# A change to a kernel

A Trainium2 kernel in raw Bass. Each change is traced through the code before it is run; then its result is given, and at the end why.

## The inputs

From the reference program:

~~~python
kernel_name = 'mk_adj_ffn_d1_adj_r2_9b5b9e'
~~~

The reference program's inputs, by name, type and shape:

~~~text
x: float32 [64, 128, 256]
adj: float32 [128, 128]
L0_gnn_w3_w: float32 [256, 512]
L0_gnn_w3_b: float32 [256]
L0_gnn_u3_w: float32 [256, 256]
L0_gnn_u3_b: float32 [256]
L0_gnn_w4_w: float32 [256, 512]
L0_gnn_w4_b: float32 [256]
L0_gnn_w5_w: float32 [256, 512]
L0_gnn_w5_b: float32 [256]
L0_gnn_u5_w: float32 [256, 256]
L0_gnn_u5_b: float32 [256]
L0_ffn_W_fc1: float32 [512, 256]
L0_ffn_b_fc1: float32 [512]
L0_ffn_W_in: float32 [2048, 512]
L0_ffn_conv_w: float32 [1024, 4]
L0_ffn_conv_b: float32 [1024]
L0_ffn_W_xproj: float32 [64, 1024]
L0_ffn_W_dt: float32 [1024, 32]
L0_ffn_b_dt: float32 [1024]
L0_ffn_A_log: float32 [1024, 16]
L0_ffn_D: float32 [1024]
L0_ffn_W_out: float32 [512, 1024]
L0_ffn_W_fc2: float32 [256, 512]
L0_ffn_b_fc2: float32 [256]
~~~

## The kernel

This version passes the check below. Parts that the changes do not touch are left out, as marked.

~~~python
from collections import namedtuple
from contextlib import ExitStack
import concourse.bass as bass
from concourse import mybir
F32 = mybir.dt.float32
BF16 = mybir.dt.bfloat16
ALU = mybir.AluOpType
ACT = mybir.ActivationFunctionType
P = 128
B, L, D = 64, 128, 256
DM, DI, NS, DR = 512, 1024, 16, 32
TAPS = 4
GB = 2
G = B // GB
W = GB * L
F = D // P
M4 = DM // P
C = DI // P
Q = 4
NQ = NS // Q
STEPS = C * NQ
ROUNDS = 3
EPS = 1e-5
CAP = 30.0
GU = 2 + 5 * ROUNDS
PU_X, PU_DT, PU_B, PU_C = C, C + 1, C + 1 + C // 2, C + 1 + C // 2 + NS // 2
PU = PU_C + NS // 2
AT_T0, AT_ROUND, ROUND_STEPS = 2, 3, 8
AT_X1, AT_NORM2, AT_TX = 27, 29, 30
AT_U = 4
AT_X = AT_U + C + 3
AT_DT = AT_X + 2
AT_MIN = AT_DT + C // 2 + 1
AT_EXP, AT_MAX, AT_DU0 = AT_MIN + 1, AT_MIN + 3, AT_MIN + 4
AT_C = STEPS - 1
AT_B = AT_C - NQ
AT_SAVE = 8
AT_GATE7, AT_OUT, AT_ADD = 2, 3, 5
COLS = {}
_n = 0
for _name, _width in (("w3b", F), ("u3b", F), ("w4b", F), ("w5b", F), ("u5b", F), ("bfc1", M4),
# ... lines 42 to 44 left out
NCOLS = _n
Group = namedtuple("Group", "n half par")
def stage_group(j, h, lag):
    par = (h - lag) % 2
    g = Group(2 * j + (h - lag), j + (h - lag - par) // 2, par)
    return None if isinstance(g.n, int) and not 0 <= g.n < G else g
def bodies(eng, body):
    def one(j, h):
        body(*(stage_group(j, h, lag) for lag in range(4)))
    for i in range(4):
        one(i // 2, i % 2)
    with eng.Fori(2, G // 2) as j:
        one(j, 0)
        one(j, 1)
    for i in range(G, G + 3):
        one(i // 2, i % 2)
def wait(eng, sem, value):
    if not isinstance(value, int) or value > 0:
        eng.wait_ge(sem, value)
def build(nc, x, adjT, w3T, w4T, w5T, u3T, u5T, fc1, winT, wxT, wdtT, wout, fc2T, bfc2, cols, out):
    ctx = ExitStack()
    with ctx:
        def sb(name, shape, dt=F32):
            return ctx.enter_context(nc.sbuf_tensor(name, shape, dt))
        def ps(name, shape, dt=F32):
            return ctx.enter_context(nc.psum_tensor(name, shape, dt))
        def sem(name):
            return ctx.enter_context(nc.semaphore(name))
        adj_sb = sb("adj_sb", [P, L])
        w3s = sb("w3s", [P, F, D])
        w43 = sb("w43", [P, F, D])
        w5s = sb("w5s", [P, F, D])
        u3 = sb("u3", [P, F, D])
        u5h = sb("u5h", [P, F, D])
# ... lines 79 to 81 left out
        wf = sb("wf", [P, C, D])
        sel = sb("sel", [96, 2 * NS, P], BF16)
        ident = sb("ident", [P, P])
        par = sb("par", [P, NCOLS])
# ... lines 86 to 97 left out
        h_tok = sb("h_tok", [P, GB, D])
        hT = sb("hT", [P, F, W])
        a_sb = sb("a_sb", [P, F, W])
        tz = sb("tz", [P, F, W])
        tr = sb("tr", [P, F, W])
        hv = sb("hv", [P, F, W])
        x1 = sb("x1", [P, GB, D])
        x1b = sb("x1b", [P, 2, GB, D])
        xnT = sb("xnT", [P, F, W])
# ... lines 107 to 112 left out
        sz2 = sb("sz2", [P, 2, C, W])
        delta = sb("delta", [P, 2, C, W])
        sp = sb("sp", [P, C, W])
# ... lines 116 to 125 left out
        yp = ps("yp", [P, 2, 2, W])
        gb = ps("gb", [P, 2, W])
# ... lines 128 to 144 left out
        rstd_done = sem("rstd_done")
        normed = sem("normed")
        gnn_mm = sem("gnn_mm")
        gnn_read = sem("gnn_read")
# ... lines 149 to 153 left out
        proj_mm = sem("proj_mm")
        proj_read = sem("proj_read")
        conv_step = sem("conv_step")
        uth_done = sem("uth_done")
        u2_done = sem("u2_done")
# ... lines 159 to 167 left out
        delta_done = sem("delta_done")
# ... lines 169 to 175 left out
        summed = sem("summed")
        y_read = sem("y_read")
        y_gated = sem("y_gated")
        out_mm = sem("out_mm")
        out_added = sem("out_added")
        block = ctx.enter_context(nc.Block())
        LOADS = [(adj_sb[:, :], adjT), (par[:, :], cols),
# ... lines 183 to 194 left out
        N_LOAD = 16 * len(LOADS)
        N_CONST = 7
        N_PREP = 16
        N_WIN = F * (2 * DI // 512)
        N_WF = C // 2
        N_FUSED = N_WIN + N_WF + 1
        def col(name, i=0, n=1):
            a = COLS[name][0] + i
            return par[:, a:a + n]
# ... lines 204 to 206 left out
        def _(sp_eng):
            for dst, src in LOADS:
                sp_eng.dma_start(dst, src).then_inc(s_load, 16)
            def body(gn, pr, sc, tl):
                if gn:
                    wait(sp_eng, gnn_read, GU * gn.n - 2 * GU + GU - 1)
                    sp_eng.dma_start(xin[:, gn.par, :, :], x_v[gn.n]).then_inc(x_landed[gn.par], 16)
                if tl:
                    wait(sp_eng, out_added, tl.n + 1)
                    sp_eng.dma_start(out_v[tl.n], x1b[:, tl.par, :, :]).then_inc(out_stored, 16)
            bodies(sp_eng, body)
            sp_eng.wait_ge(out_stored, 16 * G)
        @block.tensor
        def _(pe):
# ... lines 221 to 249 left out
            last.then_inc(s_fused, 1)
            pe.wait_ge(s_kept, N_FUSED)
            pe.wait_ge(s_const, N_CONST)
            pe.wait_ge(s_prep, N_PREP)
            def gates(pairs, first):
                for fo in range(F):
                    for i, (w, t) in enumerate(pairs):
                        for fi in range(F):
                            last = mm(gb[:, fo, :], w[:, fi, fo * P:(fo + 1) * P], t[:, fi, :],
                                      start=(first and fo == 0 and i == 0 and fi == 0),
                                      stop=(i == len(pairs) - 1 and fi == F - 1), skip_group_check=True)
                return last
            def gnn(g, n):
                def bank(use):
                    wait(pe, gnn_read, GU * g.n + use)
                if n == AT_T0:
                    pe.wait_ge(normed, 2 * g.n + 1)
                    bank(0)
                    for b in range(GB):
                        for f in range(F):
                            last = nc.tensor.transpose(gb[:, f, b * L:(b + 1) * L],
                                                       h_tok[:, b, f * P:(f + 1) * P], ident[:, :])
                    last.then_inc(gnn_mm, 1)
                k, at = divmod(n - AT_ROUND, ROUND_STEPS)
                if 0 <= k < ROUNDS:
                    if at == 0:
                        bank(1 + 5 * k)
                        for f in range(F):
                            for b in range(GB):
                                last = mm(gb[:, f, b * L:(b + 1) * L], h_tok[:, b, f * P:(f + 1) * P],
                                          adj_sb[:, :], start=True, stop=True, skip_group_check=True)
                        last.then_inc(gnn_mm, 1)
                    if at == 1:
                        bank(2 + 5 * k)
                        gates([(w3s, a_sb), (u3, hT)], True).then_inc(gnn_mm, 1)
                    if at == 2:
                        bank(3 + 5 * k)
                        gates([(w43, a_sb)], False).then_inc(gnn_mm, 1)
                    if at == 4:
                        bank(4 + 5 * k)
                        pe.wait_ge(rh_done, ROUNDS * g.n + k + 1)
                        gates([(w5s, a_sb), (u5h, tr)], True).then_inc(gnn_mm, 1)
                    if at == 7:
                        bank(5 + 5 * k)
                        pe.wait_ge(h_new, ROUNDS * g.n + k + 1)
                        gt = gb[:, :, :].rearrange("p a w -> p (a w)")
                        for b in range(GB):
                            for f in range(F):
                                last = nc.tensor.transpose(gt[:, b * D + f * P:b * D + (f + 1) * P],
                                                           hT[:, f, b * L:(b + 1) * L], ident[:, :])
                        last.then_inc(gnn_mm, 1)
                if n == AT_TX:
                    pe.wait_ge(normed, 2 * g.n + 2)
                    bank(GU - 1)
                    for b in range(GB):
                        for f in range(F):
                            last = nc.tensor.transpose(gb[:, f, b * L:(b + 1) * L],
                                                       h_tok[:, b, f * P:(f + 1) * P], ident[:, :])
                    last.then_inc(gnn_mm, 1)
            def proj_bank(g, use):
                wait(pe, proj_read, PU * g.n + use)
            def proj(g, n):
                p, z = divmod(n - AT_U, 2)
                if 0 <= p < C // 2:
                    if n == AT_U:
                        pe.wait_ge(gnn_read, GU * g.n + GU)
                    proj_bank(g, 2 * p + z)
                    for i in range(2):
                        e = (z * C + 2 * p + i) * P
                        for f in range(F):
                            last = mm(pb[:, i, :], win[:, f, e:e + P], xnT[:, f, :],
                                      start=(i == 0 and f == 0), stop=(f == F - 1), skip_group_check=True)
                    last.then_inc(proj_mm, 1)
                if n == AT_X:
                    pe.wait_ge(u2_done, C // 2 * g.n + C // 2)
                    proj_bank(g, PU_X)
                    for c in range(C):
                        last = mm(pb[0:2 * NS + DR, 0, :], wx[:, c, :], u2[:, g.par, c, :],
                                  start=(c == 0), stop=(c == C - 1))
                    last.then_inc(proj_mm, 1)
                p = n - AT_DT
                if 0 <= p < C // 2:
                    pe.wait_ge(dt_done, g.n + 1)
                    proj_bank(g, PU_DT + p)
                    for i in range(2):
                        c = 2 * p + i
                        last = mm(pb[:, i, :], wdt[:, c * P:(c + 1) * P], dt_sb[:, :],
                                  start=(i == 0), stop=True, skip_group_check=True)
                    last.then_inc(proj_mm, 1)
# ... lines 339 to 344 left out
            def rows(sc, pr, n, r):
                if pr and AT_B <= n < AT_C:
                    if n == AT_B and r == 0:
                        pe.wait_ge(split_done, pr.n + 1)
                    spread(pr, PU_B, 0, n - AT_B, r)
                if pr and n == AT_C:
                    spread(pr, PU_C, NS, 0, r)
                if sc and n < NQ - 1:
                    spread(sc, PU_C, NS, n + 1, r)
            def state_sum(g, m):
                c, q = divmod(m, NQ)
                if q == 0:
                    wait(pe, y_read, C * g.n + c - 1)
                    if c == 1:
                        wait(pe, out_added, g.n)
                src = hs if m % 2 else hc
                pe.wait_ge(hc_odd if m % 2 else hc_even, STEPS // 2 * g.n + m // 2 + 1)
                for s in range(Q):
                    last = mm(yp[:, c % 2, 0, :], ident[:, :], src[:, m // 2 % 2, s, :],
                              start=(q == 0 and s == 0), stop=(q == NQ - 1 and s == Q - 1))
                last.then_inc(summed, 1)
            def body(gn, pr, sc, tl):
                for n in range(STEPS):
                    rows(sc, pr, n, 0)
                    if n < 2 and tl:
                        state_sum(tl, STEPS - 2 + n)
                    if n >= 2 and sc:
                        state_sum(sc, n - 2)
                    rows(sc, pr, n, 1)
                    if gn:
                        gnn(gn, n)
                    if pr:
                        proj(pr, n)
                    if n == AT_OUT and tl:
                        pe.wait_ge(y_gated, C * tl.n + C)
                        for b in range(GB):
                            for c in range(C):
                                last = mm(yp[:, 1, b, :], sz2[:, tl.par, c, b * L:(b + 1) * L], wf[:, c, :],
                                          start=(b == 0 and c == 0), stop=(c == C - 1), skip_group_check=True)
                        last.then_inc(out_mm, 1)
            bodies(pe, body)
        @block.scalar
        def _(act):
# ... lines 388 to 406 left out
            def gnn(g, n):
                def filled(use):
                    act.wait_ge(gnn_mm, GU * g.n + use + 1)
                def gate(dst, bias, scale):
                    for fo in range(F):
                        last = fn(dst[:, fo, :], gb[:, fo, :], ACT.Tanh, bias=bias[:, fo:fo + 1], scale=scale)
                    last.then_inc(gnn_read, 1)
                if n == AT_T0:
                    filled(0)
                    fn(hT[:, :, :], gb[:, :, :], ACT.Copy).then_inc(gnn_read, 1)
                k, at = divmod(n - AT_ROUND, ROUND_STEPS)
                if 0 <= k < ROUNDS:
                    if at == 0:
                        filled(1 + 5 * k)
                        fn(a_sb[:, :, :], gb[:, :, :], ACT.Copy).then_inc(gnn_read, 1)
                    if at == 1:
                        filled(2 + 5 * k)
                        gate(tz, bz, 0.5)
                    if at == 2:
                        filled(3 + 5 * k)
                        gate(tr, br, 0.5)
                    if at == 4:
                        filled(4 + 5 * k)
                        gate(hv, bv, 1.0)
                    if at == 7 and k < ROUNDS - 1:
                        filled(5 + 5 * k)
                        fn(h_tok[:, :, :].rearrange("p b d -> p (b d)"),
                           gb[:, :, :].rearrange("p a w -> p (a w)"), ACT.Copy).then_inc(gnn_read, 1)
                if n == AT_TX:
                    filled(GU - 1)
                    fn(xnT[:, :, :], gb[:, :, :], ACT.Copy).then_inc(gnn_read, 1)
            def filled(g, use):
                act.wait_ge(proj_mm, PU * g.n + use + 1)
            def proj(g, n):
                p, odd = divmod(n - AT_U - 1, 2)
                if 0 <= p < C // 2 and not odd:
                    s = p % 2
                    wait(act, u2_done, C // 2 * g.n + p - 1)
                    filled(g, 2 * p)
                    for i in range(2):
                        c = 2 * p + i
                        fn(upad[:, s, i, :, TAPS - 1:TAPS - 1 + L],
                           pb[:, i, :].rearrange("p (b l) -> p b l", b=GB), ACT.Identity, bias=cu[:, c:c + 1])
                        last = fn(cv[:, s, i, :], pb[:, i, :], ACT.Identity, bias=wcu[:, c:c + 1],
                                  scale=col("convw", c * TAPS + TAPS - 1))
                    last.then_inc(proj_read, 1)
                if 0 <= p < C // 2 and odd:
                    wait(act, sz_done, C // 2 * g.n + p)
                    filled(g, 2 * p + 1)
                    for i in range(2):
                        c = 2 * p + i
                        last = fn(zb[:, i, :], pb[:, i, :], ACT.Identity, bias=cu[:, C + c:C + c + 1])
                    last.then_inc(proj_read, 1)
                    act.wait_ge(proj_read, PU * g.n + 2 * p + 2)
                    fn(zth[:, :, :], zb[:, :, :], ACT.Tanh, scale=0.5).then_inc(zth_done, 1)
                p, odd = divmod(n - AT_U - 3, 2)
                if 0 <= p < C // 2 and not odd:
                    act.wait_ge(conv_step, 3 * C * g.n + 6 * p + 6)
                    wait(act, u2_done, C // 2 * g.n + p)
                    fn(uth[:, :, :], cv[:, p % 2, :, :], ACT.Tanh, scale=0.5).then_inc(uth_done, 1)
                if n == AT_X + 1:
                    filled(g, PU_X)
                    fn(dt_sb[:, :], pb[2 * NS:2 * NS + DR, 0, :], ACT.Copy).then_inc(dt_done, 1)
                    fn(split[0:2 * NS, :], pb[0:2 * NS, 0, :], ACT.Copy).then_inc(hi_done, 1)
                if n == AT_X + 2:
                    act.wait_ge(proj_read, PU * g.n + PU_X + 1)
                    fn(split[2 * NS:4 * NS, :], rest[:, :], ACT.Copy)
                    fn(mid[:, :], rest[:, :], ACT.Copy).then_inc(mid_done, 1)
                p = n - AT_DT - 1
                if 0 <= p < C // 2:
                    filled(g, PU_DT + p)
                    for i in range(2):
                        c = 2 * p + i
                        last = fn(delta[:, g.par, c, :], pb[:, i, :], ACT.Identity, bias=col("bdt", c))
                    last.then_inc(proj_read, 1)
                if n == AT_EXP:
                    act.wait_ge(sp_min, g.n + 1)
                    fn(sp[:, :, :], sp[:, :, :], ACT.Exp).then_inc(sp_exp, 1)
                    act.wait_ge(sp_exp, g.n + 1)
                    fn(sp[:, :, :], sp[:, :, :], ACT.Ln, bias=1.0).then_inc(sp_ln, 1)
            def rows(sc, pr, n, r):
                if pr and AT_B <= n < AT_C:
                    q = n - AT_B
                    if r == 0:
                        wait(act, dbu_done, STEPS * pr.n - NQ + q + 1)
                    keep(pr, PU_B, 0, q, r)
                if pr and n == AT_C:
                    c_rows(pr, 0, r)
                if sc and n < NQ - 1:
                    c_rows(sc, n + 1, r)
            def c_rows(g, q, r):
                if r == 0:
                    wait(act, hc_odd if q % 2 else hc_even, STEPS // 2 * g.n - NQ // 2 + q // 2 + 1)
                keep(g, PU_C, 1, q, r)
# ... lines 501 to 503 left out
                fn(bc[:, which, s:s + 2, :], pb[:, :, :], ACT.Copy).then_inc(proj_read, 1)
            def decay(g, n):
                c, q = divmod(n, NQ)
                if n == 0:
                    act.wait_ge(delta_done, g.n + 1)
                if n % 2:
                    wait(act, scanned, STEPS * g.n + n - 1)
                else:
                    wait(act, dA_free, STEPS // 2 * g.n + n // 2)
                src = delta[:, g.par, c, :].rearrange("p (b l) -> p b l", b=GB)[:, :, 1:L]
                for i in range(Q):
                    last = fn(dA[:, n % 2, i, :, 1:L], src, ACT.Exp, scale=col("alog", c * NS + Q * q + i))
                last.then_inc(dA_done, 1)
            def body(gn, pr, sc, tl):
                for n in range(STEPS):
                    if n:
                        rows(sc, pr, n - 1, 1)
                    elif sc:
                        c_rows(sc, 0, 1)
                    if gn and n:
                        gnn(gn, n - 1)
                    if sc and n < STEPS - 1:
                        decay(sc, n + 1)
                    if pr and n == STEPS - 1:
                        decay(pr, 0)
                    if pr:
                        proj(pr, n)
                    rows(sc, pr, n, 0)
            bodies(act, body)
        @block.vector
        def _(dve):
# ... lines 535 to 574 left out
            def normalise(dst, src):
                for b in range(GB):
                    last = nc.vector.tensor_scalar(dst[:, b, :], src[:, b, :], mv[:, b, 0:1], rstd[:, b:b + 1],
                                                   ALU.subtract, ALU.mult)
                last.then_inc(normed, 1)
            def gnn(g, n):
                if n == 0:
                    dve.wait_ge(x_landed[g.par], 16 * g.half + 16)
                    norm_stats(xin[:, g.par, :, :], 2 * g.n + 1)
                if n == AT_T0:
                    dve.wait_ge(rstd_done, 2 * g.n + 1)
                    wait(dve, gnn_read, GU * g.n)
                    normalise(h_tok, xin[:, g.par, :, :])
                k, at = divmod(n - AT_ROUND, ROUND_STEPS)
                if 0 <= k < ROUNDS:
                    if at == 3:
                        dve.wait_ge(gnn_read, GU * g.n + 4 + 5 * k)
                        stt(tr[:, :, :], tr[:, :, :], 1.0, hT[:, :, :], ALU.add, ALU.mult).then_inc(rh_done, 1)
                    if at == 6:
                        dve.wait_ge(diff_done, ROUNDS * g.n + k + 1)
                        stt(hv[:, :, :], tz[:, :, :], 1.0, hv[:, :, :], ALU.add, ALU.mult).then_inc(gated, 1)
                        dve.wait_ge(gated, ROUNDS * g.n + k + 1)
                        stt(hT[:, :, :], hv[:, :, :], 0.5, hT[:, :, :], ALU.mult, ALU.add).then_inc(h_new, 1)
                if n == AT_X1:
                    dve.wait_ge(gnn_mm, GU * g.n + GU - 1)
                    wait(dve, x1_saved, g.n)
                    tt(x1[:, :, :].rearrange("p b d -> p (b d)"), gb[:, :, :].rearrange("p a w -> p (a w)"),
                       xin[:, g.par, :, :].rearrange("p b d -> p (b d)"), ALU.add).then_inc(gnn_read, 1)
                    dve.wait_ge(gnn_read, GU * g.n + GU - 1)
                    norm_stats(x1, 2 * g.n + 2)
                if n == AT_NORM2:
                    dve.wait_ge(rstd_done, 2 * g.n + 2)
                    normalise(h_tok, x1)
            def proj(g, n):
                p, odd = divmod(n - AT_U - 2, 2)
                if 0 <= p < C // 2 and not odd:
                    s = p % 2
                    dve.wait_ge(proj_read, PU * g.n + 2 * p + 1)
                    for k in range(TAPS - 1):
                        for i in range(2):
                            c = 2 * p + i
                            if k:
                                dve.wait_ge(conv_step, 3 * C * g.n + 6 * p + 2 * k - 1 + i)
                            acc = cv[:, s, i, :].rearrange("p (b l) -> p b l", b=GB)
                            stt(acc, upad[:, s, i, :, k:k + L], col("convw", c * TAPS + k), acc,
                                ALU.mult, ALU.add).then_inc(conv_step, 1)
                p, odd = divmod(n - AT_U - 3, 2)
                if 0 <= p < C // 2 and not odd:
                    dve.wait_ge(zth_done, C // 2 * g.n + p + 1)
                    if p == 0:
                        wait(dve, out_mm, g.n - 1)
                    stt(sz2[:, g.par, 2 * p:2 * p + 2, :], zth[:, :, :], 1.0, zb[:, :, :], ALU.add, ALU.mult)\
                        .then_inc(sz_done, 1)
                if 0 <= p < C // 2 and odd:
                    dve.wait_ge(uth_done, C // 2 * g.n + p + 1)
                    stt(u2[:, g.par, 2 * p:2 * p + 2, :], uth[:, :, :], 1.0, cv[:, p % 2, :, :],
                        ALU.add, ALU.mult).then_inc(u2_done, 1)
                if n == AT_X + 2:
                    dve.wait_ge(hi_done, g.n + 1)
                    tt(rest[:, :], pb[0:2 * NS, 0, :], split[0:2 * NS, :], ALU.subtract).then_inc(proj_read, 1)
                if n == AT_X + 3:
                    dve.wait_ge(mid_done, g.n + 1)
                    tt(split[4 * NS:6 * NS, :], rest[:, :], mid[:, :], ALU.subtract).then_inc(split_done, 1)
                if n == AT_MIN:
                    dve.wait_ge(proj_read, PU * g.n + PU_B)
                    nc.vector.tensor_scalar(sp[:, :, :], delta[:, g.par, :, :], CAP, None, ALU.min)\
                        .then_inc(sp_min, 1)
                if n == AT_MAX:
                    dve.wait_ge(sp_ln, g.n + 1)
                    tt(delta[:, g.par, :, :], delta[:, g.par, :, :], sp[:, :, :], ALU.max).then_inc(delta_done, 1)
                if n == AT_DU0:
                    dve.wait_ge(delta_done, g.n + 1)
                    wait(dve, dbu_done, STEPS * g.n - NQ)
                    input_scale(g, 0)
            def input_scale(g, c):
                tt(du[:, c % 2, :], delta[:, g.par, c, :], u2[:, g.par, c, :], ALU.mult).then_inc(du_done, 1)
# ... lines 651 to 661 left out
            def times_c(g, n):
                c, q = divmod(n, NQ)
                dve.wait_ge(scanned, STEPS * g.n + n + 1)
                if c == 0:
                    dve.wait_ge(proj_read, PU * g.n + PU_C + Q // 2 * (q + 1))
                wait(dve, summed, STEPS * g.n + n - 3)
                tt(hc[:, n // 2 % 2, :, :].rearrange("p s w -> p (s w)"),
                   dA[:, 0, :, :, :].rearrange("p s b l -> p (s b l)"),
                   bc[:, 1, Q * q:Q * q + Q, :].rearrange("p s w -> p (s w)"), ALU.mult).then_inc(hc_even, 1)
            def first_zeros(g, n):
                dve.wait_ge(hc_even, STEPS // 2 * g.n + n // 2 + 1)
                nc.vector.memset(dA[:, 0, :, :, :].rearrange("p s b l -> p (s b) l")[:, :, 0:1], 0.0)\
                    .then_inc(dA_free, 1)
            def gate_y(g, c):
                dve.wait_ge(summed, STEPS * g.n + NQ * (c + 1))
                y = u2[:, g.par, c, :]
                stt(y, y, col("dskip", c), yp[:, c % 2, 0, :], ALU.mult, ALU.add)\
                    .then_inc(y_read, 1)
                dve.wait_ge(y_read, C * g.n + c + 1)
                tt(sz2[:, g.par, c, :], y, sz2[:, g.par, c, :], ALU.mult).then_inc(y_gated, 1)
            def body(gn, pr, sc, tl):
                for n in range(STEPS):
                    if sc:
                        scan(sc, n)
                    if gn:
                        gnn(gn, n)
                    if sc and n % 2 == 0:
                        times_c(sc, n)
                    if sc and n % NQ == 1 and n // NQ < C - 1:
                        c = n // NQ + 1
                        if c >= 2:
                            dve.wait_ge(dbu_done, STEPS * sc.n + NQ * (c - 1))
                        input_scale(sc, c)
                    if sc and n >= NQ + 3 and n % NQ == 3:
                        gate_y(sc, n // NQ - 1)
                    if tl and n == AT_GATE7:
                        gate_y(tl, C - 1)
                    if tl and n == AT_ADD:
                        dve.wait_ge(out_mm, tl.n + 1)
                        dve.wait_ge(x1_saved, tl.n + 1)
                        res = x1b[:, tl.par, :, :]
                        tt(res, yp[:, 1, :, :], res, ALU.add).then_inc(out_added, 1)
                    if sc and n % 2 == 0:
                        first_zeros(sc, n)
                    if pr:
                        proj(pr, n)
            bodies(dve, body)
        @block.gpsimd
        def _(pool):
# ... lines 711 to 725 left out
            def rstd_of(done):
                pool.wait_ge(moments, done)
                tt(rstd[:, :], ve[:, :], mhalf[:, :], ALU.pow).then_inc(rstd_done, 1)
            def gnn(g, n):
                if n == 1:
                    rstd_of(2 * g.n + 1)
                k, at = divmod(n - AT_ROUND, ROUND_STEPS)
                if 0 <= k < ROUNDS and at == 5:
                    pool.wait_ge(gnn_read, GU * g.n + 5 + 5 * k)
                    tt(hv[:, :, :], hv[:, :, :], hT[:, :, :], ALU.subtract).then_inc(diff_done, 1)
                if n == AT_X1 + 1:
                    rstd_of(2 * g.n + 2)
# ... lines 738 to 746 left out
            def times_c(g, n):
                c, q = divmod(n, NQ)
                pool.wait_ge(scanned, STEPS * g.n + n + 1)
                if c == 0:
                    pool.wait_ge(proj_read, PU * g.n + PU_C + Q // 2 * (q + 1))
                h = hs[:, n // 2 % 2, :, :]
                tt(h, h, bc[:, 1, Q * q:Q * q + Q, :], ALU.mult).then_inc(hc_odd, 1)
            def body(gn, pr, sc, tl):
                for n in range(STEPS):
                    if gn:
                        gnn(gn, n)
                    if sc and n < STEPS - 1:
                        input_rows(sc, n + 1)
                    if pr and n == STEPS - 1:
                        input_rows(pr, 0)
                    if tl and n == 0:
                        times_c(tl, STEPS - 1)
                    if sc and n and n % 2 == 0:
                        times_c(sc, n - 1)
                    if pr and n == AT_SAVE:
                        pool.wait_ge(gnn_read, GU * pr.n + GU - 1)
                        wait(pool, out_stored, 16 * pr.n - 16)
                        tt(x1b[:, pr.par, :, :], x1[:, :, :],
                           bfc2_sb[:, :].unsqueeze(1).to_broadcast([P, GB, D]), ALU.add).then_inc(x1_saved, 1)
            bodies(pool, body)
def kernel(**inputs):
# ... lines 773 to 775 left out
    def get(name):
        return np.asarray(inputs[name])
# ... lines 778 to 796 left out
    args = [nc.dram_tensor(f"in_{k}", v.shape, mybir.dt.from_np(v.dtype), kind="ExternalInput").ap()
            for k, v in arrays.items()]
    args.append(nc.dram_tensor("out_0", (B, L, D), F32, kind="ExternalOutput").ap())
# ... lines 800 to 803 left out
~~~

## The check

Each version is built for the chip and then run in the instruction-level simulator with its race detector on. The run must end, and the outputs must be finite and agree with the reference within bounds. A version can fail by a data race, a semaphore race, a deadlock, NaN or inf, wrong values, a read of memory that it has not written, or a refusal by the build. The simulator fills memory that was never written with NaN and refuses most reads of bytes that still belong to an earlier tile. The race detector takes semaphore waits and drains, with what follows from them, as order. Queue order serves between TensorE's matmuls and transposes, except in the row-tile case below; on another engine it does not order a compute instruction's write after an earlier compute instruction's read, whatever the distance. It also counts as data races, when nothing orders them, two engines on one PSUM bank and 32-partition quadrant, reads included; two matmuls from different row tiles of one tiling mode into one bank and quadrant; and two Pool instructions in which different Q7 cores both read or both write the same 16 partitions, the cores being counted from each operand's start partition. A wait on an engine's compute instruction covers its earlier compute instructions. Most reads of SBUF or PSUM bytes last written under another tensor's name are refused, padding included.

## Change 1, to the kernel above

~~~diff
--- before.py
+++ after.py
@@ -23,19 +23,26 @@
 EPS = 1e-5
 CAP = 30.0
 GU = 2 + 5 * ROUNDS
-PU_X, PU_DT, PU_B, PU_C = C, C + 1, C + 1 + C // 2, C + 1 + C // 2 + NS // 2
-PU = PU_C + NS // 2
-AT_T0, AT_ROUND, ROUND_STEPS = 2, 3, 8
-AT_X1, AT_NORM2, AT_TX = 27, 29, 30
-AT_U = 4
-AT_X = AT_U + C + 3
-AT_DT = AT_X + 2
-AT_MIN = AT_DT + C // 2 + 1
-AT_EXP, AT_MAX, AT_DU0 = AT_MIN + 1, AT_MIN + 3, AT_MIN + 4
+AT_T0, AT_ROUND, ROUND_STEPS = 2, 3, 9
+AT_A, AT_ZG, AT_RG, AT_HV, AT_RH, AT_DIFF, AT_T = 0, (1, 2), 3, (4, 5), 4, 7, 8
+AT_X1 = AT_ROUND + ROUNDS * ROUND_STEPS
+AT_U = (3, 6, 10, 12)
+AT_Z = (11, 15, 24, 26)
+AT_X = (16, 17)
+AT_DT = (19, 20, 21, 22)
+AT_MIN, AT_EXP, AT_LN, AT_MAX, AT_DU0 = 23, 24, 26, (27, 28), 29
 AT_C = STEPS - 1
 AT_B = AT_C - NQ
-AT_SAVE = 8
-AT_GATE7, AT_OUT, AT_ADD = 2, 3, 5
+AT_SAVE = 13
+AT_GATE7 = 2
+AT_OUT = tuple(range(2, 2 + 2 * NQ))
+AT_ADD = (7, 12)
+PROJ_ORDER = sorted(AT_U + AT_Z + AT_X[:1] + AT_DT)
+PU_U, PU_Z, PU_DT = ([PROJ_ORDER.index(n) for n in at] for at in (AT_U, AT_Z, AT_DT))
+PU_X = PROJ_ORDER.index(AT_X[0])
+PU_B = len(PROJ_ORDER)
+PU_C = PU_B + NS // 2
+PU = PU_C + NS // 2
 COLS = {}
 _n = 0
 for _name, _width in (("w3b", F), ("u3b", F), ("w4b", F), ("w5b", F), ("u5b", F), ("bfc1", M4),
@@ -212,7 +219,7 @@
                     wait(sp_eng, gnn_read, GU * gn.n - 2 * GU + GU - 1)
                     sp_eng.dma_start(xin[:, gn.par, :, :], x_v[gn.n]).then_inc(x_landed[gn.par], 16)
                 if tl:
-                    wait(sp_eng, out_added, tl.n + 1)
+                    wait(sp_eng, out_added, GB * (tl.n + 1))
                     sp_eng.dma_start(out_v[tl.n], x1b[:, tl.par, :, :]).then_inc(out_stored, 16)
             bodies(sp_eng, body)
             sp_eng.wait_ge(out_stored, 16 * G)
@@ -251,13 +258,13 @@
             pe.wait_ge(s_kept, N_FUSED)
             pe.wait_ge(s_const, N_CONST)
             pe.wait_ge(s_prep, N_PREP)
-            def gates(pairs, first):
+            def gates(pairs, first, final=True):
                 for fo in range(F):
                     for i, (w, t) in enumerate(pairs):
                         for fi in range(F):
                             last = mm(gb[:, fo, :], w[:, fi, fo * P:(fo + 1) * P], t[:, fi, :],
                                       start=(first and fo == 0 and i == 0 and fi == 0),
-                                      stop=(i == len(pairs) - 1 and fi == F - 1), skip_group_check=True)
+                                      stop=(final and i == len(pairs) - 1 and fi == F - 1), skip_group_check=True)
                 return last
             def gnn(g, n):
                 def bank(use):
@@ -272,24 +279,28 @@
                     last.then_inc(gnn_mm, 1)
                 k, at = divmod(n - AT_ROUND, ROUND_STEPS)
                 if 0 <= k < ROUNDS:
-                    if at == 0:
+                    if at == AT_A:
                         bank(1 + 5 * k)
                         for f in range(F):
                             for b in range(GB):
                                 last = mm(gb[:, f, b * L:(b + 1) * L], h_tok[:, b, f * P:(f + 1) * P],
                                           adj_sb[:, :], start=True, stop=True, skip_group_check=True)
                         last.then_inc(gnn_mm, 1)
-                    if at == 1:
+                    if at == AT_ZG[0]:
                         bank(2 + 5 * k)
-                        gates([(w3s, a_sb), (u3, hT)], True).then_inc(gnn_mm, 1)
-                    if at == 2:
+                        gates([(w3s, a_sb)], True, False)
+                    if at == AT_ZG[1]:
+                        gates([(u3, hT)], False).then_inc(gnn_mm, 1)
+                    if at == AT_RG:
                         bank(3 + 5 * k)
                         gates([(w43, a_sb)], False).then_inc(gnn_mm, 1)
-                    if at == 4:
+                    if at == AT_HV[0]:
                         bank(4 + 5 * k)
+                        gates([(w5s, a_sb)], True, False)
+                    if at == AT_HV[1]:
                         pe.wait_ge(rh_done, ROUNDS * g.n + k + 1)
-                        gates([(w5s, a_sb), (u5h, tr)], True).then_inc(gnn_mm, 1)
-                    if at == 7:
+                        gates([(u5h, tr)], False).then_inc(gnn_mm, 1)
+                    if at == AT_T:
                         bank(5 + 5 * k)
                         pe.wait_ge(h_new, ROUNDS * g.n + k + 1)
                         gt = gb[:, :, :].rearrange("p a w -> p (a w)")
@@ -298,39 +309,42 @@
                                 last = nc.tensor.transpose(gt[:, b * D + f * P:b * D + (f + 1) * P],
                                                            hT[:, f, b * L:(b + 1) * L], ident[:, :])
                         last.then_inc(gnn_mm, 1)
-                if n == AT_TX:
-                    pe.wait_ge(normed, 2 * g.n + 2)
-                    bank(GU - 1)
-                    for b in range(GB):
-                        for f in range(F):
-                            last = nc.tensor.transpose(gb[:, f, b * L:(b + 1) * L],
-                                                       h_tok[:, b, f * P:(f + 1) * P], ident[:, :])
-                    last.then_inc(gnn_mm, 1)
+            def norm2_turned(g):
+                pe.wait_ge(normed, 2 * g.n + 2)
+                pe.wait_ge(gnn_read, GU * g.n + GU - 1)
+                for b in range(GB):
+                    for f in range(F):
+                        last = nc.tensor.transpose(gb[:, f, b * L:(b + 1) * L],
+                                                   h_tok[:, b, f * P:(f + 1) * P], ident[:, :])
+                last.then_inc(gnn_mm, 1)
             def proj_bank(g, use):
                 wait(pe, proj_read, PU * g.n + use)
             def proj(g, n):
-                p, z = divmod(n - AT_U, 2)
-                if 0 <= p < C // 2:
-                    if n == AT_U:
+                if n in AT_U or n in AT_Z:
+                    if n == AT_U[0]:
                         pe.wait_ge(gnn_read, GU * g.n + GU)
-                    proj_bank(g, 2 * p + z)
+                    proj_bank(g, PROJ_ORDER.index(n))
+                    first = 2 * AT_U.index(n) if n in AT_U else C + 2 * AT_Z.index(n)
                     for i in range(2):
-                        e = (z * C + 2 * p + i) * P
+                        e = (first + i) * P
                         for f in range(F):
                             last = mm(pb[:, i, :], win[:, f, e:e + P], xnT[:, f, :],
                                       start=(i == 0 and f == 0), stop=(f == F - 1), skip_group_check=True)
                     last.then_inc(proj_mm, 1)
-                if n == AT_X:
-                    pe.wait_ge(u2_done, C // 2 * g.n + C // 2)
-                    proj_bank(g, PU_X)
-                    for c in range(C):
+                if n in AT_X:
+                    half = AT_X.index(n)
+                    pe.wait_ge(u2_done, C // 2 * g.n + C // 4 * (half + 1))
+                    if half == 0:
+                        proj_bank(g, PU_X)
+                    for c in range(half * C // 2, (half + 1) * C // 2):
                         last = mm(pb[0:2 * NS + DR, 0, :], wx[:, c, :], u2[:, g.par, c, :],
                                   start=(c == 0), stop=(c == C - 1))
-                    last.then_inc(proj_mm, 1)
-                p = n - AT_DT
-                if 0 <= p < C // 2:
+                    if half:
+                        last.then_inc(proj_mm, 1)
+                if n in AT_DT:
                     pe.wait_ge(dt_done, g.n + 1)
-                    proj_bank(g, PU_DT + p)
+                    p = AT_DT.index(n)
+                    proj_bank(g, PU_DT[p])
                     for i in range(2):
                         c = 2 * p + i
                         last = mm(pb[:, i, :], wdt[:, c * P:(c + 1) * P], dt_sb[:, :],
@@ -355,14 +369,27 @@
                 c, q = divmod(m, NQ)
                 if q == 0:
                     wait(pe, y_read, C * g.n + c - 1)
-                    if c == 1:
-                        wait(pe, out_added, g.n)
+                    if GB <= c < 2 * GB:
+                        wait(pe, out_added, GB * g.n - 2 * GB + c + 1)
                 src = hs if m % 2 else hc
                 pe.wait_ge(hc_odd if m % 2 else hc_even, STEPS // 2 * g.n + m // 2 + 1)
                 for s in range(Q):
                     last = mm(yp[:, c % 2, 0, :], ident[:, :], src[:, m // 2 % 2, s, :],
                               start=(q == 0 and s == 0), stop=(q == NQ - 1 and s == Q - 1))
                 last.then_inc(summed, 1)
+            def out_part(g, part, alone):
+                b, c0 = divmod(part * GB * C // len(AT_OUT), C)
+                if alone and c0 == 0 and b == 0:
+                    pe.wait_ge(y_read, C * g.n + C - 1)
+                if alone and c0 == 0 and b == 1:
+                    pe.wait_ge(y_read, C * g.n + C)
+                for c in range(c0, c0 + GB * C // len(AT_OUT)):
+                    if b == 0:
+                        pe.wait_ge(y_gated, C * g.n + c + 1)
+                    last = mm(yp[:, b, 1, :], sz2[:, g.par, c, b * L:(b + 1) * L], wf[:, c, :],
+                              start=(alone and c == 0), stop=(c == C - 1), skip_group_check=True)
+                if c == C - 1:
+                    last.then_inc(out_mm, 1)
             def body(gn, pr, sc, tl):
                 for n in range(STEPS):
                     rows(sc, pr, n, 0)
@@ -371,17 +398,14 @@
                     if n >= 2 and sc:
                         state_sum(sc, n - 2)
                     rows(sc, pr, n, 1)
+                    if pr and n == 0:
+                        norm2_turned(pr)
                     if gn:
                         gnn(gn, n)
                     if pr:
                         proj(pr, n)
-                    if n == AT_OUT and tl:
-                        pe.wait_ge(y_gated, C * tl.n + C)
-                        for b in range(GB):
-                            for c in range(C):
-                                last = mm(yp[:, 1, b, :], sz2[:, tl.par, c, b * L:(b + 1) * L], wf[:, c, :],
-                                          start=(b == 0 and c == 0), stop=(c == C - 1), skip_group_check=True)
-                        last.then_inc(out_mm, 1)
+                    if tl and n in AT_OUT:
+                        out_part(tl, AT_OUT.index(n), not sc)
             bodies(pe, body)
         @block.scalar
         def _(act):
@@ -416,33 +440,33 @@
                     fn(hT[:, :, :], gb[:, :, :], ACT.Copy).then_inc(gnn_read, 1)
                 k, at = divmod(n - AT_ROUND, ROUND_STEPS)
                 if 0 <= k < ROUNDS:
-                    if at == 0:
+                    if at == AT_A:
                         filled(1 + 5 * k)
                         fn(a_sb[:, :, :], gb[:, :, :], ACT.Copy).then_inc(gnn_read, 1)
-                    if at == 1:
+                    if at == AT_ZG[1]:
                         filled(2 + 5 * k)
                         gate(tz, bz, 0.5)
-                    if at == 2:
+                    if at == AT_RG:
                         filled(3 + 5 * k)
                         gate(tr, br, 0.5)
-                    if at == 4:
+                    if at == AT_HV[1]:
                         filled(4 + 5 * k)
                         gate(hv, bv, 1.0)
-                    if at == 7 and k < ROUNDS - 1:
+                    if at == AT_T and k < ROUNDS - 1:
                         filled(5 + 5 * k)
                         fn(h_tok[:, :, :].rearrange("p b d -> p (b d)"),
                            gb[:, :, :].rearrange("p a w -> p (a w)"), ACT.Copy).then_inc(gnn_read, 1)
-                if n == AT_TX:
-                    filled(GU - 1)
-                    fn(xnT[:, :, :], gb[:, :, :], ACT.Copy).then_inc(gnn_read, 1)
+            def norm2_kept(g):
+                act.wait_ge(gnn_mm, GU * g.n + GU)
+                fn(xnT[:, :, :], gb[:, :, :], ACT.Copy).then_inc(gnn_read, 1)
             def filled(g, use):
                 act.wait_ge(proj_mm, PU * g.n + use + 1)
             def proj(g, n):
-                p, odd = divmod(n - AT_U - 1, 2)
-                if 0 <= p < C // 2 and not odd:
+                if n - 1 in AT_U:
+                    p = AT_U.index(n - 1)
                     s = p % 2
                     wait(act, u2_done, C // 2 * g.n + p - 1)
-                    filled(g, 2 * p)
+                    filled(g, PU_U[p])
                     for i in range(2):
                         c = 2 * p + i
                         fn(upad[:, s, i, :, TAPS - 1:TAPS - 1 + L],
@@ -450,31 +474,32 @@
                         last = fn(cv[:, s, i, :], pb[:, i, :], ACT.Identity, bias=wcu[:, c:c + 1],
                                   scale=col("convw", c * TAPS + TAPS - 1))
                     last.then_inc(proj_read, 1)
-                if 0 <= p < C // 2 and odd:
+                if n - 1 in AT_Z:
+                    p = AT_Z.index(n - 1)
                     wait(act, sz_done, C // 2 * g.n + p)
-                    filled(g, 2 * p + 1)
+                    filled(g, PU_Z[p])
                     for i in range(2):
                         c = 2 * p + i
                         last = fn(zb[:, i, :], pb[:, i, :], ACT.Identity, bias=cu[:, C + c:C + c + 1])
                     last.then_inc(proj_read, 1)
-                    act.wait_ge(proj_read, PU * g.n + 2 * p + 2)
+                    act.wait_ge(proj_read, PU * g.n + PU_Z[p] + 1)
                     fn(zth[:, :, :], zb[:, :, :], ACT.Tanh, scale=0.5).then_inc(zth_done, 1)
-                p, odd = divmod(n - AT_U - 3, 2)
-                if 0 <= p < C // 2 and not odd:
+                if n - 3 in AT_U:
+                    p = AT_U.index(n - 3)
                     act.wait_ge(conv_step, 3 * C * g.n + 6 * p + 6)
                     wait(act, u2_done, C // 2 * g.n + p)
                     fn(uth[:, :, :], cv[:, p % 2, :, :], ACT.Tanh, scale=0.5).then_inc(uth_done, 1)
-                if n == AT_X + 1:
+                if n == AT_X[1] + 1:
                     filled(g, PU_X)
                     fn(dt_sb[:, :], pb[2 * NS:2 * NS + DR, 0, :], ACT.Copy).then_inc(dt_done, 1)
                     fn(split[0:2 * NS, :], pb[0:2 * NS, 0, :], ACT.Copy).then_inc(hi_done, 1)
-                if n == AT_X + 2:
+                if n == AT_X[1] + 2:
                     act.wait_ge(proj_read, PU * g.n + PU_X + 1)
                     fn(split[2 * NS:4 * NS, :], rest[:, :], ACT.Copy)
                     fn(mid[:, :], rest[:, :], ACT.Copy).then_inc(mid_done, 1)
-                p = n - AT_DT - 1
-                if 0 <= p < C // 2:
-                    filled(g, PU_DT + p)
+                if n - 1 in AT_DT:
+                    p = AT_DT.index(n - 1)
+                    filled(g, PU_DT[p])
                     for i in range(2):
                         c = 2 * p + i
                         last = fn(delta[:, g.par, c, :], pb[:, i, :], ACT.Identity, bias=col("bdt", c))
@@ -482,6 +507,7 @@
                 if n == AT_EXP:
                     act.wait_ge(sp_min, g.n + 1)
                     fn(sp[:, :, :], sp[:, :, :], ACT.Exp).then_inc(sp_exp, 1)
+                if n == AT_LN:
                     act.wait_ge(sp_exp, g.n + 1)
                     fn(sp[:, :, :], sp[:, :, :], ACT.Ln, bias=1.0).then_inc(sp_ln, 1)
             def rows(sc, pr, n, r):
@@ -504,8 +530,8 @@
                 fn(bc[:, which, s:s + 2, :], pb[:, :, :], ACT.Copy).then_inc(proj_read, 1)
             def decay(g, n):
                 c, q = divmod(n, NQ)
-                if n == 0:
-                    act.wait_ge(delta_done, g.n + 1)
+                if n % (STEPS // 2) == 0:
+                    act.wait_ge(delta_done, 2 * g.n + 2 * n // STEPS + 1)
                 if n % 2:
                     wait(act, scanned, STEPS * g.n + n - 1)
                 else:
@@ -520,12 +546,14 @@
                         rows(sc, pr, n - 1, 1)
                     elif sc:
                         c_rows(sc, 0, 1)
-                    if gn and n:
-                        gnn(gn, n - 1)
                     if sc and n < STEPS - 1:
                         decay(sc, n + 1)
                     if pr and n == STEPS - 1:
                         decay(pr, 0)
+                    if pr and n == 1:
+                        norm2_kept(pr)
+                    if gn and n:
+                        gnn(gn, n - 1)
                     if pr:
                         proj(pr, n)
                     rows(sc, pr, n, 0)
@@ -587,10 +615,10 @@
                     normalise(h_tok, xin[:, g.par, :, :])
                 k, at = divmod(n - AT_ROUND, ROUND_STEPS)
                 if 0 <= k < ROUNDS:
-                    if at == 3:
+                    if at == AT_RH:
                         dve.wait_ge(gnn_read, GU * g.n + 4 + 5 * k)
                         stt(tr[:, :, :], tr[:, :, :], 1.0, hT[:, :, :], ALU.add, ALU.mult).then_inc(rh_done, 1)
-                    if at == 6:
+                    if at == AT_T:
                         dve.wait_ge(diff_done, ROUNDS * g.n + k + 1)
                         stt(hv[:, :, :], tz[:, :, :], 1.0, hv[:, :, :], ALU.add, ALU.mult).then_inc(gated, 1)
                         dve.wait_ge(gated, ROUNDS * g.n + k + 1)
@@ -602,14 +630,11 @@
                        xin[:, g.par, :, :].rearrange("p b d -> p (b d)"), ALU.add).then_inc(gnn_read, 1)
                     dve.wait_ge(gnn_read, GU * g.n + GU - 1)
                     norm_stats(x1, 2 * g.n + 2)
-                if n == AT_NORM2:
-                    dve.wait_ge(rstd_done, 2 * g.n + 2)
-                    normalise(h_tok, x1)
             def proj(g, n):
-                p, odd = divmod(n - AT_U - 2, 2)
-                if 0 <= p < C // 2 and not odd:
+                if n - 2 in AT_U:
+                    p = AT_U.index(n - 2)
                     s = p % 2
-                    dve.wait_ge(proj_read, PU * g.n + 2 * p + 1)
+                    dve.wait_ge(proj_read, PU * g.n + PU_U[p] + 1)
                     for k in range(TAPS - 1):
                         for i in range(2):
                             c = 2 * p + i
@@ -618,32 +643,36 @@
                             acc = cv[:, s, i, :].rearrange("p (b l) -> p b l", b=GB)
                             stt(acc, upad[:, s, i, :, k:k + L], col("convw", c * TAPS + k), acc,
                                 ALU.mult, ALU.add).then_inc(conv_step, 1)
-                p, odd = divmod(n - AT_U - 3, 2)
-                if 0 <= p < C // 2 and not odd:
+                if n - 2 in AT_Z:
+                    p = AT_Z.index(n - 2)
                     dve.wait_ge(zth_done, C // 2 * g.n + p + 1)
                     if p == 0:
-                        wait(dve, out_mm, g.n - 1)
+                        wait(dve, out_mm, GB * (g.n - 1))
                     stt(sz2[:, g.par, 2 * p:2 * p + 2, :], zth[:, :, :], 1.0, zb[:, :, :], ALU.add, ALU.mult)\
                         .then_inc(sz_done, 1)
-                if 0 <= p < C // 2 and odd:
+                if n - 4 in AT_U:
+                    p = AT_U.index(n - 4)
                     dve.wait_ge(uth_done, C // 2 * g.n + p + 1)
                     stt(u2[:, g.par, 2 * p:2 * p + 2, :], uth[:, :, :], 1.0, cv[:, p % 2, :, :],
                         ALU.add, ALU.mult).then_inc(u2_done, 1)
-                if n == AT_X + 2:
+                if n == AT_X[1] + 2:
                     dve.wait_ge(hi_done, g.n + 1)
                     tt(rest[:, :], pb[0:2 * NS, 0, :], split[0:2 * NS, :], ALU.subtract).then_inc(proj_read, 1)
-                if n == AT_X + 3:
+                if n == AT_X[1] + 3:
                     dve.wait_ge(mid_done, g.n + 1)
                     tt(split[4 * NS:6 * NS, :], rest[:, :], mid[:, :], ALU.subtract).then_inc(split_done, 1)
                 if n == AT_MIN:
-                    dve.wait_ge(proj_read, PU * g.n + PU_B)
+                    dve.wait_ge(proj_read, PU * g.n + PU_DT[-1] + 1)
                     nc.vector.tensor_scalar(sp[:, :, :], delta[:, g.par, :, :], CAP, None, ALU.min)\
                         .then_inc(sp_min, 1)
-                if n == AT_MAX:
+                if n in AT_MAX:
+                    half = AT_MAX.index(n)
                     dve.wait_ge(sp_ln, g.n + 1)
-                    tt(delta[:, g.par, :, :], delta[:, g.par, :, :], sp[:, :, :], ALU.max).then_inc(delta_done, 1)
+                    cs = slice(half * C // 2, (half + 1) * C // 2)
+                    tt(delta[:, g.par, cs, :], delta[:, g.par, cs, :], sp[:, cs, :], ALU.max)\
+                        .then_inc(delta_done, 1)
                 if n == AT_DU0:
-                    dve.wait_ge(delta_done, g.n + 1)
+                    dve.wait_ge(delta_done, 2 * g.n + 1)
                     wait(dve, dbu_done, STEPS * g.n - NQ)
                     input_scale(g, 0)
             def input_scale(g, c):
@@ -683,12 +712,17 @@
                 for n in range(STEPS):
                     if sc:
                         scan(sc, n)
+                    if pr and n == 0:
+                        dve.wait_ge(rstd_done, 2 * pr.n + 2)
+                        normalise(h_tok, x1)
                     if gn:
                         gnn(gn, n)
                     if sc and n % 2 == 0:
                         times_c(sc, n)
                     if sc and n % NQ == 1 and n // NQ < C - 1:
                         c = n // NQ + 1
+                        if c == C // 2:
+                            dve.wait_ge(delta_done, 2 * sc.n + 2)
                         if c >= 2:
                             dve.wait_ge(dbu_done, STEPS * sc.n + NQ * (c - 1))
                         input_scale(sc, c)
@@ -696,11 +730,12 @@
                         gate_y(sc, n // NQ - 1)
                     if tl and n == AT_GATE7:
                         gate_y(tl, C - 1)
-                    if tl and n == AT_ADD:
-                        dve.wait_ge(out_mm, tl.n + 1)
+                    if tl and n in AT_ADD:
+                        b = AT_ADD.index(n)
+                        dve.wait_ge(out_mm, GB * tl.n + b + 1)
                         dve.wait_ge(x1_saved, tl.n + 1)
-                        res = x1b[:, tl.par, :, :]
-                        tt(res, yp[:, 1, :, :], res, ALU.add).then_inc(out_added, 1)
+                        res = x1b[:, tl.par, b, :]
+                        tt(res, yp[:, b, 1, :], res, ALU.add).then_inc(out_added, 1)
                     if sc and n % 2 == 0:
                         first_zeros(sc, n)
                     if pr:
@@ -730,7 +765,7 @@
                 if n == 1:
                     rstd_of(2 * g.n + 1)
                 k, at = divmod(n - AT_ROUND, ROUND_STEPS)
-                if 0 <= k < ROUNDS and at == 5:
+                if 0 <= k < ROUNDS and at == AT_DIFF:
                     pool.wait_ge(gnn_read, GU * g.n + 5 + 5 * k)
                     tt(hv[:, :, :], hv[:, :, :], hT[:, :, :], ALU.subtract).then_inc(diff_done, 1)
                 if n == AT_X1 + 1:
@@ -753,8 +788,6 @@
                 tt(h, h, bc[:, 1, Q * q:Q * q + Q, :], ALU.mult).then_inc(hc_odd, 1)
             def body(gn, pr, sc, tl):
                 for n in range(STEPS):
-                    if gn:
-                        gnn(gn, n)
                     if sc and n < STEPS - 1:
                         input_rows(sc, n + 1)
                     if pr and n == STEPS - 1:
@@ -763,6 +796,8 @@
                         times_c(tl, STEPS - 1)
                     if sc and n and n % 2 == 0:
                         times_c(sc, n - 1)
+                    if gn:
+                        gnn(gn, n)
                     if pr and n == AT_SAVE:
                         pool.wait_ge(gnn_read, GU * pr.n + GU - 1)
                         wait(pool, out_stored, 16 * pr.n - 16)
~~~

### Trace

1. Hunks in order.
- Constants: new step tables; `ROUND_STEPS` 9, `AT_X1` 30; `PROJ_ORDER` numbers the uses of `pb`.
- SP: `out_added` threshold times `GB`.
- PE `gates`/`gnn`: z and hv groups in `gb` split over two steps.
- PE `norm2_turned`, ACT `norm2_kept`, DVE `normalise(h_tok, x1)`: moved to the `pr` stage, n = 0, 1, 0.
- PE `proj`: u, z, dt re-timed; x group halved; `proj_read`, `u2_done`.
- PE `state_sum`, `out_part`: output in `yp[:, b, 1, :]`, `start=(alone and c == 0)`; `out_mm`, `out_added`, `y_read`, `y_gated`.
- ACT, DVE `proj`: new indices; Ln split off; `delta_done` twice per group.
- ACT, Pool bodies: `gnn` moved later; DVE add per `b`.

2. `column`, `scan`, `spread`, `keep`, `input_rows`, `norm_stats` and the `pb` declaration are partly left out and are not guessed at.

3. `pb` counts. `PROJ_ORDER` = 3, 6, 10, 11, 12, 15, 16, 19, 20, 21, 22, 24, 26. `PU_U` = 0, 1, 2, 4; `PU_Z` = 3, 5, 11, 12; `PU_X` 6; `PU_DT` 7..10; `PU_B` 13; `PU` 29. The old values were 13 and 29. ACT reads at n = 4, 7, 11, 12, 13, 16, DVE `rest` at 19 (count 7), ACT at 20..23, 25, 27, each in use order. ACT's `keep` for B follows `proj` at n = 27. `AT_MIN` waits for 11, the last delta write.

4. Does the split x group survive? PE n = 16 waits for `proj_read` 6 and `u2_done` 2, n = 17 for `u2_done` 4. DVE raises these at n = 7, 10, 14, 16; the last needs `uth` (ACT n = 15), which needs conv (DVE n = 14), which needs use 4 read (ACT n = 13). `rows` writes `pb` only at n < 3 and n ≥ 27, so no `start` falls between the halves. ACT's `u2_done` waits for p − 1 (n = 11 needs 1, n = 13 needs 2) are met earlier.

5. `gb`. Round k runs n = 3+9k to 11+9k, last T at 29. In `gates(..., True, False)` only the first matmul has `start`; `fo` = 1 finds its bits clear and overwrites; the second half adds. Nothing else writes that bank between steps. `w5s` writes after `bank(4 + 5k)`, the `tr` gate read. DVE at n = 11 waits on Pool n = 10, which waits on ACT n = 9; PE T at n = 11 waits on DVE n = 11, and DVE's earlier `scan(sc, 11)` needs ACT's decay at n = 10, which does not depend on PE's T. Counts stay 17: uses 0..14 read by ACT (last at n = 27), use 15 by DVE n = 30, use 16 by `norm2_kept`.

6. Moved norm 2. Pool `rstd_of(2g+2)` at n = 31; DVE normalises at the next body's n = 0. `h_tok`'s last readers are covered by `dve.wait_ge(gnn_mm, GU * g.n + GU - 1)` at n = 30. `norm_stats` for the next group follows on DVE and overwrites `mv` just after `normalise` reads it. The statistics over `xin` come behind `x_landed` only; their internal waits are left out, and so is whether `mv` and `rstd` writes are ordered after this read. `normed` order: 2g+2 at n = 0, then 2g+3 at n = 2, behind `wait(dve, gnn_read, GU * g.n)` = 17(g+1), ACT n = 1. That count follows `gnn_mm`, which follows `normed` 2g+2, so increments are ordered. `xnT` is overwritten only after PE's earlier z at n = 26, covered by `gnn_mm`.

7. The `mv` question of step 6 remains: in the old code normalise at n = 29 was followed by DVE waits on chains through PE (`summed`, which follows `normed` via AT_TX at n = 30 only late). In the new code no printed wait lies between `normalise` and the next `mv` write. The check gives no order for a write after a read on DVE; only a wait inside `norm_stats` on `normed` would close it. The verdict cannot rest on those lines; it is an open risk.

8. Output bits in `yp`. Each `yp[:, b]` is 2 × 256 × 4 = 2 KiB, one bank. The Trainium skill, PSUM — Partial Sum Buffer, states that a first matmul clears bits of the whole bank and a later one overwrites where clear. With `sc`: `state_sum(sc, 0)` at n = 2 starts bank 0; b = 0 parts run n = 2..5, c = 0..7; c = 0 overwrites columns 256..511. At n = 6 `state_sum(sc, 4)` starts bank 1; b = 1 runs n = 6..9. The next starts are n = 10 (bank 0) and n = 14 (bank 1), after both groups end. For tl = 31 the body is i = 34, `sc` is None, `alone` starts itself.

9. Overwriting old output. Bank 0 at n = 2 for tl: previous add at DVE n = 7 of the prior body; later PE waits on `y_read` raised by DVE after that cover it. `y_gated` 8, the last that the b = 0 parts wait for, comes from DVE n = 2.

10. Bank collision: does DVE read a bank while PE writes it? Bank 0: PE writes n = 2..5 (sums m = 0..3, out). DVE n = 7 `gate_y(sc, 0)` waits `summed` 4, raised at n = 5 by `state_sum(sc, 3)`. In PE's n = 5, `out_part` part 3 writes `yp[:, 0, 1, :]` after that `state_sum`. `gate_y` reads `yp[:, 0, 0, :]`, same bank, all quadrants.

11. Does an earlier DVE wait cover part 3? `out_mm` is waited only after `gate_y` at n = 7. `times_c(sc, 6)` waits `summed` 3 (n = 4). `scan(sc, 7)` needs decay at ACT n = 6 (waits `scanned`) and probably `input_rows`; ACT before it ran `gnn(gn, 4)` at n = 5, nothing filled at `at` = 1; `gnn(gn,5)` comes after decay at n = 6. ACT n = 4 `proj` covers PE n = 3. DVE `proj` at n = 5 waits use 0 only. DVE `gnn` at n = 7 (`at` = 4, `AT_RH`) runs before `gate_y` and waits `gnn_read` 4: the `tr` gate at ACT n = 7, which waited `gnn_mm` 4, PE n = 6. PE n = 6 follows part 3, so with `gn` present the collision is closed.

12. Bodies with `sc` and `tl` but no `gn`: i = 32 (pr 31, sc 30, tl 29) and i = 33 (sc 31, tl 30). There the `AT_RH` wait is absent. At i = 32, DVE `proj` n = 7 comes after `gate_y`; ACT's read of use 1 at n = 7 reaches DVE at n = 8. At i = 33 no `pr` either; the printed DVE waits before `gate_y(sc, 0)` reach PE only through `summed` 4 and C-row reads from n ≤ 2. Pool's waits trace to `scanned` and the same reads. PE's two out matmuls at n = 5 and DVE's read of bank 0 are unordered.

13. Bank 1 alike: `gate_y(sc, 1)` at n = 11 waits `summed` 8 (n = 9); part 7 follows it at n = 9. `times_c(sc, 10)` waits `summed` 7. In i = 33 nothing printed covers part 7.

14. Remaining: `delta_done` 2g+1 and 2g+2 match the halves; `out_added` 2g−1 at c = 2 matches the b = 0 add of tl.

15. Weighing. No cycle and no wrong bit state were found. The PE write and DVE read on one `yp` bank in the tail bodies have no ordering wait, which the detector reports on any schedule; the `mv` risk of step 7 would come earlier and is of the same kind. The forecast is a data race.

Verdict before the run: it fails with a data race (chance of passing: 7 in 100).

### Result

The version failed with a data race.

~~~text
PsumBankConflict: PSUM bank conflict (core 0): DVE READ(yp) and the earlier PE WRITE(yp) both use PSUM bank 5, partitions 0-31, and nothing orders them: the earlier instruction is PE instruction #776 and engine DVE is only synchronized with PE instructions through #774.
Prior Instruction I-1139 :  PE Matmult out=[dt.float32@yp_set+768:[[1024, 128], [1, 256]]] in=[dt.float32@wf_set+1792:[[2048, 128], [1, 256]], dt.float32@sz2_set+1920:[[4096, 128], [1, 128]]] start_tensor_calc=False stop_tensor_calc=True tile_size=(128, 128) tile_position=(0, 0)  update:S[out_mm]++1
Current Instruction I-6277 : DVE TensorScalarPtr wait:S[summed]>=40 out=[dt.float32@u2_set+2304:[[4096, 128], [1, 256]]] in=[dt.float32@u2_set+2304:[[4096, 128], [1, 256]], dt.float32@par_set+191:[[198, 128], [1, 1]], dt.float32@yp_set+512:[[1024, 128], [1, 256]]] op0=AluOpType.mult reverse0=False op1=AluOpType.add reverse1=False apply_transpose=False is_tensor_scalar_addr=False is_scalar_tensor_tensor=True is_tensor_tensor_scan=False negate_second_output=False  update:S[y_read]++1
~~~

## Trying a fix

Step 13 found it: `summed` 40 is `gate_y(sc, 1)`, `sc.n` 1; PE #776 (`yp` +768, `out_mm`) ends part 7, behind #774. It strikes already in body i = 3. Needed: `out_mm` waits before both early gates, bank 0 (steps 10 to 12) included.

~~~diff
--- before.py
+++ after.py
@@ -728,4 +728,6 @@
                         input_scale(sc, c)
                     if sc and n >= NQ + 3 and n % NQ == 3:
+                        if tl and n // NQ <= GB:
+                            dve.wait_ge(out_mm, GB * tl.n + n // NQ)
                         gate_y(sc, n // NQ - 1)
                     if tl and n == AT_GATE7:
~~~

At n = 7 and 11 DVE now waits for `out_mm` 2·tl.n+1 and 2·tl.n+2, raised by parts 3 and 7. Those parts run in the PE steps whose sums the gates await anyway, and need no later DVE work, so no cycle arises. Later PE starts already wait for `y_read` and `out_added`. The `mv` reuse of step 7 got past bodies 1 and 2 unreported, so it is the smaller risk; later bodies remain untried. Chance of passing: 88 in 100.

The patched version passed the check.

The two runs confirm that `gate_y(sc, 1)` needed the `out_mm` order. That `gate_y(sc, 0)` needs it in bodies without `gn` rests on step 12, whose chains pass through left-out lines such as `scan` and `input_rows`. The two waits were not tested apart, and the patched version was not run on a chip. The `mv` reuse of body 3, at n = 0, also came before the reported read on DVE, so not every body after 2 was untried. The patch cures the fault. It orders `gate_y(sc, 0)` after part 3 and `gate_y(sc, 1)` after part 7, two matmuls each. In bodies with `gn`, `AT_RH` already covered bank 0.

## Why change 1 failed

The rule, in the check and in the Trainium skill, PSUM — Partial Sum Buffer, is that two engines on one bank and quadrant need ordering even on disjoint columns. In the passing kernel the output was one burst at n = 3, and DVE waited on `out_mm` at n = 5, before any `gate_y(sc, ...)`. On a chip an overlap would raise the collision error and corrupt reads, per that page.

The trace in hindsight. Step 13 decided it: it names the pair that was reported. Step 15 is too narrow in "in the tail bodies". Step 13 tested only i = 33; at n = 11 DVE's `AT_T` waits reach PE n = 8 only (`diff_done`, `hv` gate, `gnn_mm` 5), so bank 1 is open in full bodies too. Step 11's closure holds for bank 0, which went unreported at i = 3. Step 7's "no printed wait" passes over the `x_landed` wait, which step 6 names; that wait stands between the two in the code, but what raises it is not ordered after `normalise`, so it does not close the question. Step 7 is also too strict in "only a wait inside `norm_stats` on `normed` would close it": a wait on any DVE compute instruction issued after `normalise` covers `normalise` too. The `mv` doubt of steps 6 and 7 rested on left-out `norm_stats`; the patched version keeps those lines and passed, so it is no race for the checker.

To carry over. When two engines touch one PSUM bank and 32-partition quadrant, reads included, check that waits or drains order each pair of accesses one way or the other, whatever columns they name. A wait for the write of the reader's own columns does not cover a later write to the same bank. Test each bank separately, in a full pipeline body as well as the tail.
